# A change to a kernel

A Trainium2 kernel in raw Bass. Each change is traced through the code before it is run; then its result is given, and at the end why.

## The inputs

From the reference program:

~~~python
kernel_name = 'mk_xattn_seq_d1_seqx_r4_661fa9'
~~~

The reference program's inputs, by name, type and shape:

~~~text
x: float32 [32, 256, 256]
ctx_768: float32 [32, 256, 192]
L0_xattn_Wq1: float32 [256, 1024]
L0_xattn_Wk1: float32 [256, 1024]
L0_xattn_Wv1: float32 [256, 1024]
L0_xattn_Wo1: float32 [1024, 256]
L0_xattn_bo1: float32 [256]
L0_xattn_Wq2: float32 [256, 1024]
L0_xattn_Wk2: float32 [192, 1024]
L0_xattn_Wv2: float32 [192, 1024]
L0_xattn_Wo2: float32 [1024, 256]
L0_xattn_bo2: float32 [256]
L0_xattn_Wp: float32 [256, 2048]
L0_xattn_bp: float32 [2048]
L0_xattn_W2: float32 [1024, 256]
L0_xattn_b2: float32 [256]
L0_xattn_g1: float32 [256]
L0_xattn_be1: float32 [256]
L0_xattn_g2: float32 [256]
L0_xattn_be2: float32 [256]
L0_xattn_g3: float32 [256]
L0_xattn_be3: float32 [256]
~~~

## The kernel

This version passes the check below. Parts that the changes do not touch are left out, as marked.

~~~python
from contextlib import ExitStack
import concourse.bass as bass
from concourse import mybir
F32 = mybir.dt.float32
F32R = mybir.dt.float32r
ALU = mybir.AluOpType
ACT = mybir.ActivationFunctionType
AX_X = mybir.AxisListType.X
P = 128
DIM = 256
KT = DIM // P
SEQ = 256
TT = SEQ // P
HEADS = 16
DHEAD = 64
INNER = HEADS * DHEAD
PAIRS = HEADS // 2
CTX = 192
FF = 4 * DIM
EPS = 1e-5
SCALE = DHEAD ** -0.5
HEAD_ROWS = (slice(0, DHEAD), slice(DHEAD, P))
RING = 4
SCORES, EXPS, NORMED, TURNED, LOADED, WEIGHTED, PROJECTED = 1, 2, 3, 4, 6, 6, 8
# ... lines 25 to 31 stand in the diff
def counts(c):
    return not isinstance(c, int) or c > 0
def sequences(nc, eng, n, step):
    def sequence(b, part, stage):
        for p in range(0, PAIRS, 2):
            step(b, p, part, stage)
    sequence(0, FIRST, SELF)
    sequence(1, LOOP, SELF)
    with nc.Fori(2, n - 1, engines=[eng.engine], hint_back_edge=True) as b:
        sequence(b, LOOP, SELF)
    sequence(n - 1, LAST, SELF)
    sequence(n, SEAM, CROSS)
    with nc.Fori(n + 1, 2 * n - 1, engines=[eng.engine], hint_back_edge=True) as b:
        sequence(b, LOOP, CROSS)
    sequence(2 * n - 1, LAST, CROSS)
    for p in range(0, PROJECTED, 2):
        step(2 * n, p, DRAIN, CROSS)
def ahead(part, stage):
    return part in (FIRST, LOOP, SEAM) or part == LAST and stage == SELF
def stage_ahead(part, stage):
    return CROSS if part == LAST else stage
def stage_behind(part, stage):
    return SELF if part == SEAM else stage
def second(b, stage):
    return isinstance(b, int) and b == 1 and stage == SELF
def alive(part, p, lag):
    return p >= lag if part == FIRST else p < lag if part == DRAIN else True
def make_identity(nc, pool, ident, made):
    pool.memset(ident[:], 0.0).then_inc(made, 1)
    pool.wait_ge(made, 1)
    pool.affine_select(out=ident[:], in_=ident[:], compare_op=ALU.not_equal, fill=1.0, base=0,
                       pattern=[[-1, P]], channel_multiplier=1).then_inc(made, 1)
WEIGHTS = ("wq", "wk", "wv", "wo")
W_COLS = KT * INNER
class AttentionWeights:
    def __init__(self, buffer, loaded, hi_ready, lo_ready, sources):
        self.w_hi, self.w_lo, self.w_raw = buffer
# ... lines 69 to 81 left out
    def load(self, sp):
        for w, src in self.sources.items():
            dst = self.raw(w)
            if src.shape[0] == CTX:
                sp.dma_start(dst[:, 0:INNER], src[0:P, :]).then_inc(self.loaded[w], 16)
                sp.dma_start(dst[0:CTX - P, INNER:], src[P:CTX, :]).then_inc(self.loaded[w], 16)
                sp.dma_start(dst[CTX - P:P, INNER:], src[P:CTX, :]).then_inc(self.loaded[w], 16)
            else:
                sp.dma_start(dst.rearrange("p (k n) -> p k n", n=src.shape[1]),
                             src.rearrange("(k p) n -> p k n", p=P)).then_inc(self.loaded[w], 16)
    def split_high(self, act, w):
        act.wait_ge(self.loaded[w], self.count(w))
        act.activation(self.hi(w), self.raw(w), ACT.Copy,
                       scale=SCALE if w == "wq" else 1.0).then_inc(self.hi_ready[w], 1)
    def split_low(self, eng, w):
        eng.wait_ge(self.hi_ready[w], 1)
        if w == "wq":
            eng.scalar_tensor_tensor(self.lo(w), self.raw(w), SCALE, self.hi(w).bitcast(F32),
                                     ALU.mult, ALU.subtract).then_inc(self.lo_ready[w], 1)
        else:
            eng.tensor_tensor(self.lo(w), self.raw(w), self.hi(w).bitcast(F32),
                              ALU.subtract).then_inc(self.lo_ready[w], 1)
WP_PARTS = 4
class FeedForwardWeights:
    def __init__(self, buffer, loaded, hi_ready, lo_ready, wp, w2):
        self.loaded, self.hi_ready, self.lo_ready, self.wp, self.w2 = loaded, hi_ready, lo_ready, wp, w2
        self.hi, self.lo, self.raw = (b[:, 0:3 * W_COLS] for b in buffer)
        self.hi_free, _, self.raw_free = (b[:, 3 * W_COLS:4 * W_COLS] for b in buffer)
        self.wp_hi, self.wp_lo, self.raw_wp = (b[:, 0:2 * W_COLS] for b in buffer)
        self.w2_hi, self.w2_lo, self.raw_w2 = (b[:, 2 * W_COLS:3 * W_COLS] for b in buffer)
    def load(self, sp, i):
        if i < KT:
            sp.dma_start(self.raw_wp.rearrange("p (k n) -> p k n", k=KT)[:, i],
                         self.wp[i * P:(i + 1) * P, :]).then_inc(self.loaded["wp"], 16)
        else:
            sp.dma_start(self.raw_w2.rearrange("p (k n) -> p k n", n=DIM),
# ... lines 118 to 121 left out
    def split_high(self, act, i):
        if i < WP_PARTS:
            act.wait_ge(self.loaded["wp"], 16 * KT)
# ... lines 125 to 127 left out
        act.activation(self.hi[:, c], self.raw[:, c], ACT.Copy).then_inc(self.hi_ready, 1)
    def split_low(self, eng, i):
        eng.wait_ge(self.hi_ready, i + 1)
        c = self.part(i)
        eng.tensor_tensor(self.lo[:, c], self.raw[:, c], self.hi[:, c].bitcast(F32),
                          ALU.subtract).then_inc(self.lo_ready, 1)
GROUP = 2
GT = GROUP * TT
GTOK = GROUP * SEQ
HT = FF // P
DOWN = 2
class FeedForward:
    def __init__(self, nc, es, weights, x_in, bp, b2, gamma, beta):
        def sem(name):
            return es.enter_context(nc.semaphore("ff_" + name))
# ... lines 143 to 148 left out
        self.b2_row = kept("b2", [P, DIM], F32)
        self.gamma_c = kept("gamma", [P, KT], F32)
        self.beta_c = kept("beta", [P, KT], F32)
        self.ident = kept("ident", [P, P], F32)
        self.pause = kept("pause", [P, 1], F32)
        self.minus_half = kept("minus_half", [P, GT], F32)
        self.xt = weights.raw_free.rearrange("p (s t d) -> p s t d", s=2, d=DIM)
        self.h_hi = weights.hi_free.rearrange("p (s k q) -> p s k q", s=2, k=KT)
        with ExitStack() as overlay:
            def sb(name, shape, dt):
                return overlay.enter_context(nc.sbuf_tensor("ff_" + name, shape, dt))
# ... lines 160 to 162 left out
            self.rstd = sb("rstd", [P, GT], F32)
            self.xnorm = sb("xnorm", [P, GT, DIM], F32)
            self.h_t = sb("h_t", [P, KT, GTOK], F32)
            self.h_lo = sb("h_lo", [P, 2, KT, GTOK], F32R)
            self.xres = sb("xres", [P, GT, DIM], F32)
            self.yout = sb("yout", [P, GT, DIM], F32)
# ... lines 169 to 178 left out
        self.xnorm_ready = sem("xnorm_ready")
        self.h_transposed = sem("h_transposed")
        self.h_t_ready = sem("h_t_ready")
        self.h_hi_ready = sem("h_hi_ready")
        self.h_ready = sem("h_ready")
# ... lines 184 to 190 left out
    def load_first(self, sp):
        sp.dma_start(self.xt[:, 0], self.x[0].rearrange("(t p) d -> p t d", p=P)).then_inc(self.x_loaded[0], 16)
    def norm_stats(self, nc, dve, b, parity):
        dve.wait_ge(self.x_loaded[parity], 8 * (b - parity) + 16)
        for t in range(GT):
            nc.vector.bn_stats(self.stats[:, t], self.xt[:, parity, t]).then_inc(self.stats_ready, 1)
# ... lines 197 to 202 left out
    def norm_power(self, pool, b):
        pool.wait_ge(self.var_ready, b + 1)
        if counts(c := b):
            pool.wait_ge(self.xnorm_ready, c)
        pool.tensor_tensor(self.rstd[:], self.var_eps[:], self.minus_half[:], ALU.pow).then_inc(self.rstd_ready, 1)
    def norm_apply(self, nc, dve, b, parity):
        dve.wait_ge(self.rstd_ready, b + 1)
        if counts(c := b):
            dve.wait_ge(self.h_transposed, c)
        for t in range(GT):
            last = nc.vector.tensor_scalar(self.xnorm[:, t], self.xt[:, parity, t], self.meanvar[:, t, 0:1],
                                           self.rstd[:, t:t + 1], ALU.subtract, ALU.mult)
        last.then_inc(self.xnorm_ready, 1)
    def transpose_first(self, nc, pe, banks):
        pe.wait_ge(self.xnorm_ready, 1)
        for k in range(KT):
            for t in range(GT):
                last = nc.tensor.transpose(banks[k][:, t * P:(t + 1) * P], self.xnorm[:, t, k * P:(k + 1) * P],
                                           self.ident[:])
        last.then_inc(self.h_transposed, 1)
    def scale_first(self, act, banks):
        act.wait_ge(self.consts_loaded, 64)
        act.wait_ge(self.h_transposed, 1)
        for k in range(KT):
            last = act.activation(self.h_t[:, k], banks[k][:], ACT.Identity, bias=self.beta_c[:, k:k + 1],
                                  scale=self.gamma_c[:, k:k + 1])
        last.then_inc(self.h_t_ready, 1)
        act.wait_ge(self.h_t_ready, 1)
        act.activation(self.h_hi[:, 0], self.h_t[:], ACT.Copy).then_inc(self.h_hi_ready, 1)
    def low_first(self, nc, dve):
        dve.wait_ge(self.h_hi_ready, 1)
        nc.vector.tensor_tensor(self.h_lo[:, 0], self.h_t[:], self.h_hi[:, 0].bitcast(F32),
                                ALU.subtract).then_inc(self.h_ready, 1)
def attention(nc, tag, x_in, ctx_in, x_out, weights, bo, gamma, beta, ff, y_stored):
    n = x_in[SELF].shape[0]
    with ExitStack() as es:
        def sb(name, shape, dt):
            return es.enter_context(nc.sbuf_tensor(tag + name, shape, dt))
        def bank(name, banks=1):
            return es.enter_context(nc.psum_tensor(tag + name, [P, banks * 512], F32))
# ... lines 243 to 254 stand in the diff
        by_k = [{w: (s.hi(w).rearrange("p (k n) -> p k n", k=KT), s.lo(w).rearrange("p (k n) -> p k n", k=KT))
                 for w in ("wq", "wk", "wv")} for s in weights]
        wo_hi = [s.hi("wo").rearrange("p (k n) -> p k n", k=PAIRS) for s in weights]
        wo_lo = [s.lo("wo").rearrange("p (k n) -> p k n", k=PAIRS) for s in weights]
        gamma_c = sb("gamma", [P, 2, KT], F32)
        beta_c = sb("beta", [P, 2, KT], F32)
        bo_row = sb("bo", [P, 2, DIM], F32)
# ... lines 262 to 264 left out
        xres = sb("xres", [P, TT, DIM], F32)
# ... lines 266 to 268 left out
        rstd = sb("rstd", [P, TT], F32)
        yout = sb("yout", [P, TT, DIM], F32)
        qk_hi = sb("qk_hi", [P, 2, 2 * SEQ], F32R)
        qk_lo = sb("qk_lo", [P, 2, 2 * SEQ], F32R)
        v = sb("v", [P, TT, INNER], F32)
# ... lines 274 to 279 stand in the diff
        row_inv = sb("row_inv", [P, RING, 2 * TT], F32)
        o_hi = sb("o_hi", [P, 2, SEQ], F32R)
        o_lo = sb("o_lo", [P, 2, SEQ], F32R)
# ... lines 283 to 286 left out
        ps_misc = bank("ps_misc")
# ... lines 288 to 294 left out
        ctx_loaded = sem("ctx_loaded")
# ... lines 296 to 300 left out
        centred = sem("centred")
        xnorm_ready = sem("xnorm_ready")
        h_transposed = sem("h_transposed")
# ... lines 304 to 311 stand in the diff
        qk_done = sem("qk_done")
        qk_hi_ready = sem("qk_hi_ready")
        qk_ready = sem("qk_ready")
        v_done = sem("v_done")
        v_ready = sem("v_ready")
# ... lines 317 to 325 left out
        o_hi_ready = sem("o_hi_ready")
        o_ready = sem("o_ready")
        wo_done = sem("wo_done")
# ... lines 329 to 334 stand in the diff
        @block.sync
        def _(sp):
            def load_context(local):
                c = rows(ctx_in[local])
                sp.dma_start(ct[:, :, 0:CTX], c).then_inc(ctx_loaded, 16)
# ... lines 340 to 350 stand in the diff
            def store(b, stage):
                sp.wait_ge(y_added, b + 1)
                sp.dma_start(rows(x_out[stage][b - n * stage]), yout[:]).then_inc(y_stored, 16)
            def store_turn(b, p):
                s = PAIRS * b + p - TURNED
                slot = (p - TURNED) % PAIRS
                sp.wait_ge(turned, s + 1)
                for i in range(QUADS):
# ... lines 359 to 364 stand in the diff
                sp.dma_start(probs_t[:, slot % RING], turns[slot].rearrange("j k i n -> (j k) (i n)")
                             ).then_inc(turn_loaded[slot % RING], 16)
            def step(b, p, part, stage):
# ... lines 368 to 378 stand in the diff
                    sp.wait_ge(v_done, PAIRS // 2 * n)
                    sp.wait_ge(qk_done, PAIRS * n)
                    ff_w.load(sp, p // 2 - 1)
# ... lines 382 to 387 left out
                if part != FIRST and p == 2:
                    if counts(c := 16 * (b - 1)):
                        sp.wait_ge(y_stored, c)
                    load_residual(b - 1, stage_behind(part, stage))
            sp.dma_start(xt[:], rows(x_in[SELF][0])).then_inc(x_loaded, 16)
            weights[SELF].load(sp)
            sequences(nc, sp, n, step)
            store(2 * n - 1, CROSS)
        @block.gpsimd
        def _(pool):
            make_identity(nc, pool, ident, ident_made)
# ... lines 399 to 402 left out
            def norm_power(b):
                pool.wait_ge(meanvar_ready, TT * (b + 1))
                if counts(c := b):
                    pool.wait_ge(xnorm_ready, c)
                pool.tensor_tensor(var_eps[:], meanvar[:, :, 1], eps[:], ALU.add).then_inc(var_ready, 1)
                pool.wait_ge(var_ready, b + 1)
# ... lines 409 to 427 stand in the diff
                pool.tensor_tensor(xres[:], xres[:], bias, ALU.add).then_inc(xres_ready, 1)
            def normalise(b, p):
                s = PAIRS * b + p - NORMED
                slot = (p - NORMED) % RING
                pool.wait_ge(inv_ready, s + 1)
                scale = row_inv[:, slot].unsqueeze(2).to_broadcast([P, 2 * TT, SEQ])
                tile = probs[:, slot % 2].rearrange("p h t k -> p (h t) k")
                pool.tensor_tensor(tile, tile, scale, ALU.mult).then_inc(probs_ready, 1)
            def step(b, p, part, stage):
# ... lines 437 to 439 left out
                if part != FIRST and p == 4:
                    residual(b - 1, stage_behind(part, stage))
                if ahead(part, stage) and p == 2:
                    norm_power(b + 1)
                    norm_apply(b + 1)
                if second(b, stage) and p == 4:
                    weights[CROSS].split_low(pool, "wk")
                if part == LAST and stage == SELF and p == 4:
                    weights[CROSS].split_low(pool, "wo")
                if ahead(part, stage) and p == 6:
                    low_h(b + 1)
                    if stage_ahead(part, stage) == CROSS:
# ... lines 452 to 460 left out
            pool.wait_ge(h_ready, 1)
            weights[SELF].split_low(pool, "wo")
# ... lines 463 to 465 left out
        def _(act):
            with nc.allow_non_contiguous_dma(reason="columns of 128 scales"):
                for stage in (SELF, CROSS):
# ... lines 469 to 472 left out
            for stage in (SELF, CROSS):
                act.dma_start(bo_row[:, stage], bo[stage].partition_broadcast(P)).then_inc(biases_loaded, 16)
            def exps(s, slot, h):
                act.wait_ge(neg_max_ready, 2 * s + h + 1)
                if counts(c := s - 1):
                    act.wait_ge(turned, c)
                for t in range(TT):
                    i = TT * h + t
                    last = act.activation(probs[:, slot % 2, h, t], scores[:, slot % 2, h, t], ACT.Exp,
                                          bias=neg_max[:, slot % 2, i:i + 1],
# ... lines 483 to 493 stand in the diff
            def high_h(b):
                act.wait_ge(h_t_ready, b + 1)
                if counts(c := PAIRS * b):
                    act.wait_ge(qk_done, c)
                if counts(c := PAIRS // 2 * b):
# ... lines 499 to 510 stand in the diff
                if counts(c := PAIRS * (b - 1) + p + 2):
                    act.wait_ge(pv_done, c)
                act.activation(v[:, :, quarter * V_COLS:(quarter + 1) * V_COLS],
                               ps_misc[:].rearrange("p (t n) -> p t n", n=V_COLS), ACT.Copy).then_inc(v_ready, 1)
            def high_o(b, p):
                act.wait_ge(pv_done, PAIRS * b + p - PROJECTED + 2)
                act.activation(o_hi[:].rearrange("p s q -> p (s q)"), ps_o[:], ACT.Copy).then_inc(o_hi_ready, 1)
            def high_parts(g, p):
                act.wait_ge(qk_done, g + 1)
                if counts(c := g - 1):
                    act.wait_ge(scores_done, c)
                act.activation(qk_hi[:, p % 2], ps_qk[:], ACT.Copy).then_inc(qk_hi_ready, 1)
            def step(b, p, part, stage):
                g = PAIRS * b + p
                if alive(part, p, PROJECTED):
                    high_o(b, p)
                if part != DRAIN:
                    high_parts(g, p)
                    copy_v(b, p)
                if alive(part, p, EXPS):
# ... lines 531 to 539 stand in the diff
                    high_parts(g + 1, p + 1)
                if alive(part, p + 1, EXPS):
                    for h in range(2):
                        exps(g + 1 - EXPS, (p + 1 - EXPS) % RING, h)
                if second(b, stage) and p in (0, 2):
                    weights[CROSS].split_high(act, WEIGHTS[p // 2])
                if part == LAST and stage == SELF and p in (0, 2):
                    weights[CROSS].split_high(act, WEIGHTS[2 + p // 2])
# ... lines 548 to 550 left out
                if part == DRAIN and p == 4:
                    ff.scale_first(act, (ps_qk, ps_misc))
            weights[SELF].split_high(act, "wq")
            weights[SELF].split_high(act, "wk")
            act.wait_ge(scales_loaded, 64)
            scale_shift(0, SELF)
            high_h(0)
            weights[SELF].split_high(act, "wv")
            weights[SELF].split_high(act, "wo")
            sequences(nc, act, n, step)
        @block.vector
        def _(dve):
            def norm_stats(b):
                dve.wait_ge(x_loaded, 16 * (b + 1))
                for t in range(TT):
                    nc.vector.bn_stats(stats[:, t], xt[:, t]).then_inc(stats_ready, 1)
                dve.wait_ge(stats_ready, TT * (b + 1))
# ... lines 568 to 576 stand in the diff
                nc.vector.tensor_tensor(yout[:].rearrange("p t d -> p (t d)"), ps_y[:],
# ... lines 578 to 585 stand in the diff
                nc.vector.tensor_reduce(neg_max[:, slot, r], scores[:, slot, h], AX_X, ALU.max,
                                        negate=True).then_inc(neg_max_ready, 1)
            def low_parts(g, p):
                slot = p % 2
                dve.wait_ge(qk_hi_ready, g + 1)
                if counts(c := g - 1):
                    dve.wait_ge(scores_done, c)
                nc.vector.tensor_tensor(qk_lo[:, slot], ps_qk[:], qk_hi[:, slot].bitcast(F32),
                                        ALU.subtract).then_inc(qk_ready, 1)
            def turn(b, p):
                s = PAIRS * b + p - TURNED
                slot = (p - TURNED) % 2
                dve.wait_ge(probs_ready, s + 1)
                if counts(c := stored_count(b, p - TURNED - 2)):
                    dve.wait_ge(turn_stored[slot], c)
                nc.vector.transpose(blocks[:, slot].rearrange("p (j a q) -> p a j q", j=QUADS, q=QUAD),
                                    probs[:, slot].rearrange("p h t (k j q) -> p (h t k) j q", j=QUADS, q=QUAD)
                                    ).then_inc(turned, 1)
            def inverse(b, p):
                s = PAIRS * b + p - NORMED
# ... lines 606 to 608 left out
            def low_o(b, p):
                dve.wait_ge(o_hi_ready, PAIRS // 2 * b + (p - PROJECTED) // 2 + 1)
                nc.vector.tensor_tensor(o_lo[:].rearrange("p s q -> p (s q)"), ps_o[:],
                                        o_hi[:].rearrange("p s q -> p (s q)").bitcast(F32),
                                        ALU.subtract).then_inc(o_ready, 1)
            def step(b, p, part, stage):
                g = PAIRS * b + p
# ... lines 616 to 620 left out
                    turn(b, p)
                if part != DRAIN:
                    low_parts(g, p)
                if part != FIRST and p == 6:
# ... lines 625 to 630 stand in the diff
                    norm_stats(b + 1)
                if alive(part, p, SCORES):
# ... lines 633 to 640 stand in the diff
                    low_context(b + 1 - n)
                if alive(part, p + 1, SCORES):
                    for h in range(2):
                        maxima(g + 1 - SCORES, (p + 1 - SCORES) % 2, h)
                if second(b, stage) and p == 4:
                    weights[CROSS].split_low(nc.vector, "wq")
                if part == LAST and stage == SELF and p == 4:
                    weights[CROSS].split_low(nc.vector, "wv")
# ... lines 649 to 656 left out
            for w in ("wq", "wk", "wv"):
                weights[SELF].split_low(nc.vector, w)
            sequences(nc, dve, n, step)
        @block.tensor
        def _(pe):
            def terms(stage, source_h, w):
                hi, lo = by_k[stage][w]
                if source_h:
                    for k in range(KT):
                        yield h_hi[:, k], hi[:, k]
                        yield h_hi[:, k], lo[:, k]
                    for k in range(KT):
                        yield h_lo[:, k], hi[:, k]
                else:
                    yield c_hi[:, 0], hi[:, 0]
                    yield c_hi[:, 0], lo[:, 0]
                    yield c_hi[:, 1], hi[:, 1]
                    yield c_hi[:, 1], lo[:, 1]
                    yield c_lo[:], hi[:, 0]
            def project_pair(out, p, stage, source_h, w, h_count=None, c_count=None):
                passes = list(terms(stage, source_h, w))
                for i, (a, m) in enumerate(passes):
                    if h_count is not None and i == 2 * KT:
                        pe.wait_ge(h_ready, h_count)
                    if c_count is not None and i == len(passes) - 1:
                        pe.wait_ge(c_lo_ready, c_count)
                    last = nc.tensor.matmul(out, m[:, p * P:(p + 1) * P], a, start=i == 0, stop=i == len(passes) - 1)
                return last
            def project_v(b, p, part, stage):
# ... lines 686 to 695 stand in the diff
                for t in range(TT):
                    for j, (a, m) in enumerate(passes):
                        last = nc.tensor.matmul(ps_misc[:, t * V_COLS:(t + 1) * V_COLS], a[:, t * P:(t + 1) * P],
# ... lines 699 to 721 stand in the diff
                    pe.wait_ge(qk_ready, c)
                if part in (FIRST, SEAM) and p == 0:
                    pe.wait_ge(weights[stage].lo_ready["wq"], 1)
                project_pair(ps_qk[:, 0:SEQ], p, stage, True, "wq", b + 1 if p == 0 else None)
                if part in (FIRST, SEAM) and p == 0:
                    pe.wait_ge(weights[stage].lo_ready["wk"], 1)
                first = stage == CROSS and p == 0
                if first:
                    pe.wait_ge(c_packed_ready, b - n + 1)
                project_pair(ps_qk[:, SEQ:2 * SEQ], p, stage, stage == SELF, "wk",
                             c_count=b - n + 1 if first else None).then_inc(qk_done, 1)
            def score(b, p):
                s = PAIRS * b + p - SCORES
                slot = (p - SCORES) % 2
                pe.wait_ge(qk_ready, s + 1)
                if counts(c := 2 * (s - 1)):
                    pe.wait_ge(exps_done, c)
                passes = ((qk_hi, qk_hi), (qk_lo, qk_hi), (qk_hi, qk_lo))
                for i, (q, k) in enumerate(passes):
                    for t in range(TT):
                        for h in range(2):
                            rows = HEAD_ROWS[h]
                            last = nc.tensor.matmul(scores[:, slot, h, t], q[rows, slot, t * P:(t + 1) * P],
                                                    k[rows, slot, SEQ:2 * SEQ], start=i == 0 and t == 0,
                                                    stop=i == len(passes) - 1 and t == TT - 1,
                                                    skip_group_check=True)
                last.then_inc(scores_done, 1)
            def weigh(b, p):
                q = (p - WEIGHTED) % PAIRS
                seq = b if p >= WEIGHTED else b - 1
                pe.wait_ge(v_ready, PAIRS // 2 * seq + q // 2 + 1)
                if counts(c := PAIRS // 2 * b + (p - WEIGHTED) // 2):
                    pe.wait_ge(o_ready, c)
                slot = (p - WEIGHTED) % RING
                pe.wait_ge(turn_loaded[slot], 16 * (PAIRS // RING * b + (p - WEIGHTED) // RING + 1))
                turned_t = probs_t[:, slot].rearrange("p (i h t k q) -> p h k t i q", h=2, t=TT, k=TT, q=QUAD)
                half = q % 2
                for k in range(TT):
                    for h in range(2):
                        c = (2 * q + h) * DHEAD
                        last = nc.tensor.matmul(
                            ps_o[DHEAD * h:DHEAD * (h + 1), half * SEQ:(half + 1) * SEQ],
                            v[:, k, c:c + DHEAD], turned_t[:, h, k], start=k == 0 and half == 0,
                            stop=k == TT - 1 and half == 1, skip_group_check=True)
                last.then_inc(pv_done, 1)
            def project_out(b, p, stage):
                q = p % PAIRS
                if q == 0:
                    pe.wait_ge(weights[stage].lo_ready["wo"], 1)
                pe.wait_ge(o_ready, PAIRS // 2 * b + (p - PROJECTED) // 2 + 1)
                for t in range(TT):
                    for i, (a, m) in enumerate(((o_hi, wo_hi[stage]), (o_lo, wo_hi[stage]),
                                                (o_hi, wo_lo[stage]))):
                        last = nc.tensor.matmul(ps_y[:, t * DIM:(t + 1) * DIM], a[:, q % 2, t * P:(t + 1) * P],
                                                m[:, q], start=q == 0 and t == 0 and i == 0,
                                                stop=q == PAIRS - 1 and t == TT - 1 and i == 2,
                                                skip_group_check=True)
                last.then_inc(wo_done, 1)
            def step(b, p, part, stage):
                if part != DRAIN:
                    project_qk(b, p, part, stage)
                    project_v(b, p, part, stage)
                for pair in (p, p + 1):
                    if alive(part, pair, PROJECTED):
# ... lines 786 to 795 stand in the diff
                    if alive(part, pair, SCORES):
                        score(b, pair)
                for pair in (p, p + 1):
# ... lines 799 to 805 stand in the diff
    x_in, weights = f.x, f.weights
    with ExitStack() as es:
        def bank(name, banks=1):
            return es.enter_context(nc.psum_tensor(tag + name, [P, banks * 512], F32))
        def sem(name):
            return es.enter_context(nc.semaphore(tag + name))
        wp_hi = weights.wp_hi.rearrange("p (k n) -> p k n", k=KT)
        wp_lo = weights.wp_lo.rearrange("p (k n) -> p k n", k=KT)
        w2_hi = weights.w2_hi.rearrange("p (k n) -> p k n", n=DIM)
        w2_lo = weights.w2_lo.rearrange("p (k n) -> p k n", n=DIM)
        bp_c, b2_row, gamma_c, beta_c, ident = f.bp_c, f.b2_row, f.gamma_c, f.beta_c, f.ident
        xt, xres, xnorm, yout = f.xt, f.xres, f.xnorm, f.yout
        h_t, h_hi, h_lo = f.h_t, f.h_hi, f.h_lo
# ... lines 819 to 823 left out
        y_stored = sem("y_stored")
        xres_ready = sem("xres_ready")
        x_loaded, xnorm_ready, h_transposed = f.x_loaded, f.xnorm_ready, f.h_transposed
        h_t_ready, h_hi_ready, h_ready = f.h_t_ready, f.h_hi_ready, f.h_ready
# ... lines 828 to 836 left out
        def rows(group):
            return group.rearrange("(t p) d -> p t d", p=P)
        def groups(eng, step):
            for j in range(HT):
                step(0, 0, j, FIRST)
# ... lines 842 to 852 left out
        def _(sp):
            def load(b, parity):
                if counts(c := b - 1):
                    sp.wait_ge(xnorm_ready, c)
                    sp.wait_ge(xres_ready, c)
                sp.dma_start(xt[:, parity], rows(x_in[b])).then_inc(x_loaded[parity], 16)
            def store(b):
                sp.wait_ge(y_added, 2 * (b + 1))
                sp.dma_start(rows(x_out[b]), yout[:]).then_inc(y_stored, 16)
            sp.wait_ge(before, before_count)
# ... lines 863 to 875 left out
        def _(pool):
            def residual(b, parity):
                pool.wait_ge(x_loaded[parity], 8 * (b - parity) + 16)
                if counts(c := 2 * b):
                    pool.wait_ge(y_added, c)
                if counts(c := 16 * b):
                    pool.wait_ge(y_stored, c)
                bias = b2_row[:].unsqueeze(1).to_broadcast([P, GT, DIM])
                pool.tensor_tensor(xres[:], xt[:, parity], bias, ALU.add).then_inc(xres_ready, 1)
            pool.wait_ge(f.consts_loaded, 64)
            residual(0, 0)
            f.norm_power(pool, 1)
            with pool.Fori(1, n - 1, 2) as b:
                for parity in (1, 0):
                    residual(b + 1 - parity, parity)
                    f.norm_power(pool, b + 2 - parity)
            residual(n - 1, 1)
        @block.scalar
        def _(act):
            act.wait_ge(f.consts_loaded, 64)
            def step(b, parity, j, part):
# ... lines 897 to 901 left out
                if counts(c := i - 1):
# ... lines 903 to 906 left out
                if counts(c := i - 1):
                    act.wait_ge(down_done, c)
                act.activation(u_hi[:, slot], gated[:, slot], ACT.Copy).then_inc(u_hi_ready, 1)
            groups(act, step)
        @block.vector
        def _(dve):
            def scale_shift(b):
                dve.wait_ge(h_transposed, b + 1)
                for k in range(KT):
                    last = nc.vector.tensor_scalar(h_t[:, k], ps_ht[:, k * GTOK:(k + 1) * GTOK], gamma_c[:, k:k + 1],
                                                   beta_c[:, k:k + 1], ALU.mult, ALU.add)
                last.then_inc(h_t_ready, 1)
            def split_h(b, parity):
                dve.wait_ge(h_t_ready, b + 1)
                if counts(c := HT * (b - 1)):
                    dve.wait_ge(a_done, c)
                nc.vector.tensor_copy(h_hi[:, parity], h_t[:]).then_inc(h_hi_ready, 1)
                dve.wait_ge(h_hi_ready, b + 1)
                nc.vector.tensor_tensor(h_lo[:, parity], h_t[:], h_hi[:, parity].bitcast(F32),
                                        ALU.subtract).then_inc(h_ready, 1)
            dve.wait_ge(f.consts_loaded, 64)
            def step(b, parity, j, part):
                i = HT * b + j
                slot = j % 2
                if part != DRAIN:
                    dve.wait_ge(a_done, i + 1)
                    dve.wait_ge(gelu_ready, i + 1)
                    if counts(c := i - 1):
# ... lines 935 to 937 left out
                if j == DOWN - 1 and part != FIRST:
# ... lines 939 to 946 left out
                if part != DRAIN:
                    dve.wait_ge(u_hi_ready, i + 1)
                    if counts(c := i - 1):
                        dve.wait_ge(down_done, c)
                    nc.vector.tensor_tensor(u_lo[:, slot], gated[:, slot], u_hi[:, slot].bitcast(F32),
                                            ALU.subtract).then_inc(u_ready, 1)
                if part in (FIRST, LOOP):
# ... lines 954 to 963 left out
        def _(pe):
            def transpose_h(b):
                pe.wait_ge(xnorm_ready, b + 1)
                if counts(c := b):
                    pe.wait_ge(h_t_ready, c)
                for k in range(KT):
                    for t in range(GT):
                        last = nc.tensor.transpose(ps_ht[:, k * GTOK + t * P:k * GTOK + (t + 1) * P],
                                                   xnorm[:, t, k * P:(k + 1) * P], ident[:])
                last.then_inc(h_transposed, 1)
            def up(out, column, parity, done):
                passes = [t for k in range(KT) for t in ((wp_hi, h_hi, k), (wp_hi, h_lo, k), (wp_lo, h_hi, k))]
                for i, (w, h, k) in enumerate(passes):
                    last = nc.tensor.matmul(out, w[:, k, column:column + P], h[:, parity, k], start=i == 0, stop=i == 5)
                last.then_inc(done, 1)
            def step(b, parity, j, part):
                i = HT * b + j
                slot = j % 2
                if part != DRAIN:
                    pe.wait_ge(h_ready, b + 1)
                    if part == FIRST and j == 0:
                        pe.wait_ge(weights.lo_ready, WP_PARTS + 1)
                    if counts(c := i - 1):
                        pe.wait_ge(gelu_ready, c)
                    up(ps_gate[slot][:], FF + j * P, parity, gate_done)
                    if counts(c := i - 1):
                        pe.wait_ge(gated_ready, c)
                    up(ps_a[slot][:], j * P, parity, a_done)
                if alive(part, j, DOWN):
                    q = (j - DOWN) % HT
                    pe.wait_ge(u_ready, i - DOWN + 1)
                    if q == 0:
                        if counts(c := 2 * b):
                            pe.wait_ge(y_added, c)
                    for t in range(GT):
                        for s, (a, m) in enumerate(((u_hi, w2_hi), (u_lo, w2_hi), (u_hi, w2_lo))):
                            last = nc.tensor.matmul(ps_y[:, t * DIM:(t + 1) * DIM], a[:, q % 2, t * P:(t + 1) * P],
# ... lines 1001 to 1003 left out
                    last.then_inc(down_done, 1)
                if part in (FIRST, LOOP) and j == 4:
# ... lines 1006 to 1011 left out
def block_program(nc, a, out):
    x1 = nc.dram_tensor("after_self_attention", a["x"].shape, F32).ap()
    x2 = nc.dram_tensor("after_cross_attention", a["x"].shape, F32).ap()
    w = {k[len(_W):]: v for k, v in a.items() if k.startswith(_W)}
    with ExitStack() as es:
# ... lines 1017 to 1025 left out
        def attention_weights(tag, buffer, names):
            return AttentionWeights(buffer, sems(tag + "loaded", WEIGHTS), sems(tag + "hi_ready", WEIGHTS),
# ... lines 1028 to 1033 left out
        y_stored = es.enter_context(nc.semaphore("y_stored"))
# ... lines 1035 to 1038 left out
def kernel(**inputs):
# ... lines 1040 to 1044 left out
    for name in _INS:
        arrays["in_" + name] = np.ascontiguousarray(inputs[name])
        aps[name] = nc.dram_tensor("in_" + name, arrays["in_" + name].shape, F32, kind="ExternalInput").ap()
    out = nc.dram_tensor("out", arrays["in_x"].shape, F32, kind="ExternalOutput").ap()
# ... lines 1049 to 1051 left out
~~~

## The check

Each version is built for the chip and then run in the instruction-level simulator with its race detector on. The run must end, and the outputs must be finite and agree with the reference within bounds. A version can fail by a data race, a semaphore race, a deadlock, NaN or inf, wrong values, a read of memory that it has not written, or a refusal by the build. The simulator fills memory that was never written with NaN and refuses most reads of bytes that still belong to an earlier tile.

## Change 1, to the kernel above

~~~diff
--- before.py
+++ after.py
@@ -25,7 +25,8 @@
 QUAD = 32
 QUADS = P // QUAD
 TURN = 2 * TT * TT * QUAD
-TURN_CONTEXT, TURN_H = 2, 4
+TURN_CONTEXT, TURN_X = 2, 4
+X_TURN = TT * KT * QUAD
 V_COLS = INNER // 4
 FIRST, LOOP, LAST, DRAIN, SEAM = range(5)
 SELF, CROSS = range(2)
@@ -243,12 +244,11 @@
         def sem(name):
             return es.enter_context(nc.semaphore(tag + name))
         xt = sb("xt", [P, TT, DIM], F32)
-        xnorm = sb("xnorm", [P, TT, DIM], F32)
         h_t = sb("h_t", [P, KT, SEQ], F32)
         h_hi = sb("h_hi", [P, KT, SEQ], F32R)
         h_lo = sb("h_lo", [P, KT, SEQ], F32R)
         ct = sb("ct", [P, TT, DIM], F32)
-        c_t = sb("c_t", [P, KT, SEQ], F32)
+        c_t = sb("c_t", [P, QUADS * X_TURN], F32)
         c_hi = sb("c_hi", [P, KT, SEQ], F32R)
         c_lo = sb("c_lo", [P, SEQ], F32R)
         ident, ff_w = ff.ident, ff.weights
@@ -274,6 +274,10 @@
         probs = sb("probs", [P, 2, 2, TT, SEQ], F32)
         blocks = sb("blocks", [P, 2, QUADS * TURN], F32)
         probs_t = sb("probs_t", [P, RING, QUADS * TURN], F32)
+        x_blocks = sb("x_blocks", [P, QUADS * X_TURN], F32)
+        x_back = sb("x_back", [P, QUADS * X_TURN], F32)
+        x_turns = nc.dram_tensor(tag + "x_turns", [QUADS, QUAD, QUADS, X_TURN], F32).ap()
+        c_turns = nc.dram_tensor(tag + "c_turns", [QUADS, QUAD, QUADS, X_TURN], F32).ap()
         turns = nc.dram_tensor(tag + "turns", [PAIRS, QUADS, QUAD, QUADS, TURN], F32).ap()
         neg_max = sb("neg_max", [P, 2, 2 * TT], F32)
         row_sum = sb("row_sum", [P, RING, 2 * TT], F32)
@@ -304,8 +308,12 @@
         h_t_ready = sem("h_t_ready")
         h_hi_ready = sem("h_hi_ready")
         h_ready = sem("h_ready")
-        c_transposed = sem("c_transposed")
-        c_t_ready = sem("c_t_ready")
+        x_turned = sem("x_turned")
+        x_turn_stored = sem("x_turn_stored")
+        x_back_loaded = sem("x_back_loaded")
+        c_turned = sem("c_turned")
+        c_turn_stored = sem("c_turn_stored")
+        c_back_loaded = sem("c_back_loaded")
         c_hi_ready = sem("c_hi_ready")
         c_packed_ready = sem("c_packed_ready")
         c_lo_ready = sem("c_lo_ready")
@@ -329,6 +337,10 @@
         y_added = sem("y_added")
         def rows(seq):
             return seq.rearrange("(t p) d -> p t d", p=P)
+        def by_token(buffer):
+            return buffer.rearrange("p (i t k q) -> p k t i q", i=QUADS, t=TT, k=KT)
+        def tokens(rows):
+            return rows.rearrange("p (t i q) -> p t i q", t=TT, i=QUADS)
         def stored_count(b, q):
             return 16 * QUADS * (PAIRS // 2 * b + q // 2 + 1)
         block = es.enter_context(nc.Block())
@@ -340,11 +352,14 @@
                 sp.dma_start(ct[:, :, CTX:DIM], c[:, :, P:CTX]).then_inc(ctx_loaded, 16)
             def load_next(b, stage):
                 local = b - n * stage
-                sp.wait_ge(xnorm_ready, b)
+                if isinstance(b, int) and b == 1:
+                    sp.wait_ge(h_transposed, 1)
+                else:
+                    sp.wait_ge(x_turned, b - 1)
                 sp.dma_start(xt[:], rows(x_in[stage][local])).then_inc(x_loaded, 16)
                 if stage == CROSS:
                     if counts(local):
-                        sp.wait_ge(c_transposed, local)
+                        sp.wait_ge(c_turned, local)
                     load_context(local)
             def load_residual(b, stage):
                 sp.dma_start(xres[:], rows(x_in[stage][b - n * stage])).then_inc(residual_loaded, 16)
@@ -359,6 +374,23 @@
                     sp.dma_start(turns[slot, :, :, i].rearrange("j k n -> k j n"),
                                  blocks[QUAD * i:QUAD * (i + 1), slot % 2].rearrange("k (j n) -> k j n", j=QUADS)
                                  ).then_inc(turn_stored[slot % 2], 16)
+            def store_bands(buffer, bands, stored):
+                for i in range(QUADS):
+                    sp.dma_start(bands[:, :, i].rearrange("j k n -> k j n"),
+                                 buffer[QUAD * i:QUAD * (i + 1)].rearrange("k (j n) -> k j n", j=QUADS)
+                                 ).then_inc(stored, 16)
+            def store_context(local):
+                sp.wait_ge(c_turned, local + 1)
+                store_bands(x_blocks, c_turns, c_turn_stored)
+            def store_x(b):
+                sp.wait_ge(x_turned, b)
+                store_bands(x_blocks, x_turns, x_turn_stored)
+            def load_context_back(local):
+                sp.wait_ge(c_turn_stored, 16 * QUADS * (local + 1))
+                sp.dma_start(c_t[:], c_turns.rearrange("j k i n -> (j k) (i n)")).then_inc(c_back_loaded, 16)
+            def load_x_back(b):
+                sp.wait_ge(x_turn_stored, 16 * QUADS * b)
+                sp.dma_start(x_back[:], x_turns.rearrange("j k i n -> (j k) (i n)")).then_inc(x_back_loaded, 16)
             def load_turn(b, p):
                 slot = (p - LOADED) % PAIRS
                 sp.wait_ge(turn_stored[slot % 2], stored_count(b, p - LOADED))
@@ -368,11 +400,20 @@
                 for pair in (p, p + 1):
                     if alive(part, pair, LOADED):
                         load_turn(b, pair)
+                context = ahead(part, stage) and stage_ahead(part, stage) == CROSS
                 if ahead(part, stage) and p == 0:
                     load_next(b + 1, stage_ahead(part, stage))
+                if context and p == TURN_CONTEXT + 2:
+                    load_context_back(b + 1 - n)
+                if ahead(part, stage) and p == TURN_X + 2:
+                    load_x_back(b + 1)
                 for pair in (p, p + 1):
                     if alive(part, pair, TURNED):
                         store_turn(b, pair)
+                if context and p == TURN_CONTEXT:
+                    store_context(b + 1 - n)
+                if ahead(part, stage) and p == TURN_X:
+                    store_x(b + 1)
                 if part == FIRST and p == 2:
                     weights[CROSS].load(sp)
                 if part == SEAM and p >= 2:
@@ -409,19 +450,18 @@
                 pool.tensor_tensor(rstd[:], var_eps[:], minus_half[:], ALU.pow).then_inc(rstd_ready, 1)
             def norm_apply(b):
                 pool.wait_ge(rstd_ready, b + 1)
-                if counts(c := b):
-                    pool.wait_ge(h_transposed, c)
                 mean = meanvar[:, :, 0:1].to_broadcast([P, TT, DIM])
-                pool.tensor_tensor(xnorm[:], xt[:], mean, ALU.subtract).then_inc(centred, 1)
+                pool.tensor_tensor(xt[:], xt[:], mean, ALU.subtract).then_inc(centred, 1)
                 pool.wait_ge(centred, b + 1)
-                pool.tensor_tensor(xnorm[:], xnorm[:], rstd[:].unsqueeze(2).to_broadcast([P, TT, DIM]),
+                pool.tensor_tensor(xt[:], xt[:], rstd[:].unsqueeze(2).to_broadcast([P, TT, DIM]),
                                    ALU.mult).then_inc(xnorm_ready, 1)
             def low_h(b):
                 pool.wait_ge(h_hi_ready, b + 1)
                 pool.tensor_tensor(h_lo[:], h_t[:], h_hi[:].bitcast(F32), ALU.subtract).then_inc(h_ready, 1)
             def low_context(local):
                 pool.wait_ge(c_hi_ready, local + 1)
-                pool.tensor_tensor(c_lo[:], c_t[:, 0], c_hi[:, 0].bitcast(F32), ALU.subtract).then_inc(c_lo_ready, 1)
+                pool.tensor_tensor(tokens(c_lo[:]), by_token(c_t[:])[:, 0], tokens(c_hi[:, 0].bitcast(F32)),
+                                   ALU.subtract).then_inc(c_lo_ready, 1)
             def residual(b, stage):
                 pool.wait_ge(residual_loaded, 16 * (b + 1))
                 bias = bo_row[:, stage].unsqueeze(1).to_broadcast([P, TT, DIM])
@@ -483,11 +523,16 @@
                                           accum_out=row_sum[:, slot, i:i + 1])
                 last.then_inc(exps_done, 1)
             def scale_shift(b, stage):
-                act.wait_ge(h_transposed, b + 1)
-                if counts(c := b):
-                    act.wait_ge(h_ready, c)
+                first = isinstance(b, int) and b == 0
+                if first:
+                    act.wait_ge(h_transposed, 1)
+                else:
+                    act.wait_ge(x_back_loaded, 16 * b)
+                    act.wait_ge(h_ready, b)
                 for k in range(KT):
-                    last = act.activation(h_t[:, k], ps_misc[:, k * SEQ:(k + 1) * SEQ], ACT.Identity,
+                    out, source = ((h_t[:, k], ps_misc[:, k * SEQ:(k + 1) * SEQ]) if first else
+                                   (tokens(h_t[:, k]), by_token(x_back[:])[:, k]))
+                    last = act.activation(out, source, ACT.Identity,
                                           bias=beta_c[:, stage, k:k + 1],
                                           scale=gamma_c[:, stage, k:k + 1])
                 last.then_inc(h_t_ready, 1)
@@ -499,12 +544,14 @@
                     act.wait_ge(v_done, c)
                 act.activation(h_hi[:], h_t[:], ACT.Copy).then_inc(h_hi_ready, 1)
             def high_context(b):
-                act.wait_ge(c_t_ready, b - n + 1)
+                act.wait_ge(c_back_loaded, 16 * (b - n + 1))
                 if counts(c := PAIRS * b):
                     act.wait_ge(qk_done, c)
                 if counts(c := PAIRS // 2 * b):
                     act.wait_ge(v_done, c)
-                act.activation(c_hi[:], c_t[:], ACT.Copy).then_inc(c_hi_ready, 1)
+                for k in range(KT):
+                    last = act.activation(tokens(c_hi[:, k]), by_token(c_t[:])[:, k], ACT.Copy)
+                last.then_inc(c_hi_ready, 1)
             def copy_v(b, p):
                 quarter = p // 2
                 act.wait_ge(v_done, PAIRS // 2 * b + quarter + 1)
@@ -531,9 +578,8 @@
                     for h in range(2):
                         exps(g - EXPS, (p - EXPS) % RING, h)
                 if part != DRAIN:
-                    if ahead(part, stage) and p == TURN_H:
+                    if ahead(part, stage) and p == 6:
                         scale_shift(b + 1, stage_ahead(part, stage))
-                    if ahead(part, stage) and p == 6:
                         high_h(b + 1)
                         if stage_ahead(part, stage) == CROSS:
                             high_context(b + 1)
@@ -568,9 +614,21 @@
                 nc.vector.memset(pause[:], 0.0)
                 for t in range(TT):
                     nc.vector.bn_aggr(meanvar[:, t], stats[:, t]).then_inc(meanvar_ready, 1)
-            def context_copy(local):
-                dve.wait_ge(c_transposed, local + 1)
-                nc.vector.tensor_copy(c_t[:].rearrange("p k q -> p (k q)"), ps_misc[:]).then_inc(c_t_ready, 1)
+            def turn_rows(rows, turned_rows):
+                nc.vector.transpose(x_blocks[:].rearrange("p (j a q) -> p a j q", j=QUADS, q=QUAD),
+                                    rows.rearrange("p t (k j q) -> p (t k) j q", j=QUADS, q=QUAD)
+                                    ).then_inc(turned_rows, 1)
+            def turn_context(b):
+                dve.wait_ge(ctx_loaded, 32 * (b - n + 1))
+                dve.wait_ge(x_turn_stored, 16 * QUADS * (b - 1))
+                turn_rows(ct[:], c_turned)
+            def turn_x(b, stage):
+                dve.wait_ge(xnorm_ready, b + 1)
+                if stage == CROSS:
+                    dve.wait_ge(c_turn_stored, 16 * QUADS * (b - n + 1))
+                elif counts(c := 16 * QUADS * (b - 1)):
+                    dve.wait_ge(x_turn_stored, c)
+                turn_rows(xt[:], x_turned)
             def output(b):
                 dve.wait_ge(wo_done, PAIRS * (b + 1))
                 dve.wait_ge(xres_ready, b + 1)
@@ -578,8 +636,8 @@
                                         xres[:].rearrange("p t d -> p (t d)"), ALU.add).then_inc(y_added, 1)
             def low_context(local):
                 dve.wait_ge(c_hi_ready, local + 1)
-                nc.vector.tensor_tensor(c_hi[64:P, 1], c_t[64:P, 1], c_hi[64:P, 1].bitcast(F32),
-                                        ALU.subtract).then_inc(c_packed_ready, 1)
+                nc.vector.tensor_tensor(tokens(c_hi[64:P, 1]), by_token(c_t[64:P])[:, 1],
+                                        tokens(c_hi[64:P, 1].bitcast(F32)), ALU.subtract).then_inc(c_packed_ready, 1)
             def maxima(s, slot, h):
                 r = slice(TT * h, TT * h + TT)
                 dve.wait_ge(scores_done, s + 1)
@@ -625,6 +683,10 @@
                     output(b - 1)
                 if alive(part, p + 1, TURNED):
                     turn(b, p + 1)
+                if ahead(part, stage) and p == TURN_CONTEXT and stage_ahead(part, stage) == CROSS:
+                    turn_context(b + 1)
+                if ahead(part, stage) and p == TURN_X:
+                    turn_x(b + 1, stage_ahead(part, stage))
                 if alive(part, p + 1, NORMED):
                     inverse(b, p + 1)
                 if ahead(part, stage) and p == 2:
@@ -633,8 +695,6 @@
                     maxima(g - SCORES, (p - SCORES) % 2, 0)
                 if part != DRAIN:
                     low_parts(g + 1, p + 1)
-                if ahead(part, stage) and p == TURN_CONTEXT and stage_ahead(part, stage) == CROSS:
-                    context_copy(b + 1 - n)
                 if alive(part, p, SCORES):
                     maxima(g - SCORES, (p - SCORES) % 2, 1)
                 if ahead(part, stage) and p == 6 and stage_ahead(part, stage) == CROSS:
@@ -686,10 +746,8 @@
                 quarter = p // 2
                 if counts(c := PAIRS // 2 * b + quarter):
                     pe.wait_ge(v_ready, c)
-                if ahead(part, stage) and p == TURN_CONTEXT + 2 and stage_ahead(part, stage) == CROSS:
-                    pe.wait_ge(c_t_ready, b + 2 - n)
-                if ahead(part, stage) and p == TURN_H + 2:
-                    pe.wait_ge(h_t_ready, b + 2)
+                if part == FIRST and p == 0:
+                    pe.wait_ge(h_t_ready, 1)
                 if part in (FIRST, SEAM) and p == 0:
                     pe.wait_ge(weights[stage].lo_ready["wv"], 1)
                 passes = list(terms(stage, stage == SELF, "wv"))
@@ -699,23 +757,13 @@
                                                 m[:, quarter * V_COLS:(quarter + 1) * V_COLS],
                                                 start=j == 0, stop=j == len(passes) - 1)
                 last.then_inc(v_done, 1)
-            def transposes(src, done):
+            def transpose_first():
+                pe.wait_ge(xnorm_ready, 1)
                 for k in range(KT):
                     for t in range(TT):
                         last = nc.tensor.transpose(ps_misc[:, k * SEQ + t * P:k * SEQ + (t + 1) * P],
-                                                   src[:, t, k * P:(k + 1) * P], ident[:])
-                last.then_inc(done, 1)
-            def transpose_h(b, stage):
-                pe.wait_ge(xnorm_ready, b + 1)
-                if counts(c := PAIRS // 2 * b - 1):
-                    pe.wait_ge(v_ready, c)
-                if stage == CROSS:
-                    pe.wait_ge(c_t_ready, b - n + 1)
-                transposes(xnorm, h_transposed)
-            def transpose_context(b):
-                pe.wait_ge(ctx_loaded, 32 * (b - n + 1))
-                pe.wait_ge(v_ready, PAIRS // 2 * b - 2)
-                transposes(ct, c_transposed)
+                                                   xt[:, t, k * P:(k + 1) * P], ident[:])
+                last.then_inc(h_transposed, 1)
             def project_qk(b, p, part, stage):
                 pe.wait_ge(h_hi_ready, b + 1)
                 if counts(c := PAIRS * b + p):
@@ -786,10 +834,6 @@
                         project_out(b, pair, stage_behind(part, stage))
                 if part != DRAIN:
                     project_qk(b, p + 1, part, stage)
-                if ahead(part, stage) and p == TURN_CONTEXT and stage_ahead(part, stage) == CROSS:
-                    transpose_context(b + 1)
-                if ahead(part, stage) and p == TURN_H:
-                    transpose_h(b + 1, stage_ahead(part, stage))
                 if part == DRAIN and p == 4:
                     ff.transpose_first(nc, pe, (ps_qk, ps_misc))
                 for pair in (p, p + 1):
@@ -799,7 +843,7 @@
                     if alive(part, pair, WEIGHTED):
                         weigh(b, pair)
             pe.wait_ge(ident_made, 2)
-            transpose_h(0, SELF)
+            transpose_first()
             sequences(nc, pe, n, step)
 def feed_forward(nc, tag, f, x_out, before, before_count):
     n = f.x.shape[0]
~~~

### Trace

1. Diff, in order.
- Constants: `TURN_X = 4`, `X_TURN = 128`.
- `xnorm` goes. `c_t` becomes `[P, 512]`, still 2048 bytes. `x_blocks` and `x_back` are added (2048 bytes each), with DRAM scratch `x_turns` and `c_turns`.
- Semaphores: two removed, six added. View helpers `by_token` and `tokens` are added.
- SP: `load_next` has new waits. `store_context`, `store_x`, `load_context_back` and `load_x_back` are added.
- Pool: normalises in place in `xt`. `low_context` uses views.
- Act: `scale_shift` reads `x_back` and moves to p 6. `high_context` reads `c_t` through views.
- DVE: `turn_context` and `turn_x` replace `context_copy`.
- PE: transposes go except the first, and `project_v` waits change.

2. Is the layout right? The DVE transpose works on 32×32 blocks, as the Trainium skill's VectorE page says. Input `p (t k) j q` of partition band i gives `x_blocks[32i+r, j, (t k), q]` = token 32i+q of tile t, feature 128k+32j+r. The store writes `[j, r, i, n]`, and the load reads `(j k) (i n)`. So partition 32j+r holds `(i t k q)`, and `by_token(...)[:, k]` yields t, i, q, matching `tokens` (128t+32i+q). Example: i=3, t=1, k=1, q=5 sits at 384+64+32+5=485 and goes to column 229. All four i bands are stored before the load, so every scratch byte is written. Operands have at most three free dims. Both SBUF inputs of the sliced DVE op start at partition 64.

3. Can `xt` be overwritten early or normalised early? Pool's `norm_apply(b)` waits `rstd_ready`, which follows `meanvar_ready`, which DVE issues after waiting `stats_ready`; the bn_stats reads are over. The second in-place op waits `centred`. `load_next(1)` waits `h_transposed` 1, raised by the PE's read of `xt`. `load_next(2)` waits `x_turned` 1, raised by `turn_x(1)`. `load_next(n)` waits n-1. The old `xnorm_ready` wait also protected `meanvar`; `turn_x(b-1)` waits `xnorm_ready` b, so it is still implied.

4. `x_blocks` has one slot for two kinds of turn. For SELF b=1 the count is 0, so no wait. For b=2, `x_turn_stored` 64 means store_x(1) landed. For b=n, `turn_context(n)` waits 64(n-1), which is store_x(n-1). Then `turn_x(n, CROSS)` waits `c_turn_stored` 64, the store of local 0. `turn_context(n+1)` waits 64n. Each wait is for a full total; the next group of four DMAs cannot start before a later DVE turn, so no other increments meet it. That satisfies the Trainium skill's DMA rule that only the full count shows landing.

5. Could the scratch or `x_back` be rewritten while in use? store_x(b+1) needs `turn_x(b+1)`. DVE earlier ran `low_parts` of sequence b, which waits `qk_hi_ready`, after `qk_done`, after PE's `h_hi_ready` b+1, after Act's `scale_shift(b)`, which waited `x_back_loaded` 16b and then read `x_back`. Both are free. For `c_turns` the route is `c_back_loaded`, `high_context`, `c_hi_ready`, then DVE's `low_context`.

6. `c_t` has three readers: Act, DVE and Pool. Before `turn_context(b+1)` at p 2, PE at p 0 of sequence b waited `c_packed_ready` and `c_lo_ready`, then raised `qk_done`, which reached DVE through `low_parts`. So all readers of local b-n precede `c_turned`, hence the stores and the reload. `h_t`: `scale_shift(b)` waits `h_ready` b, after Pool's last read. Split `c_hi` writes still increment on the last one.

7. `ps_misc` lost waits. Act now reads a transpose there only for sequence 0. PE's `project_v` at FIRST, p 0, waits `h_t_ready` 1 after that read. Later quarters wait `v_ready` 4b+quarter. No later transpose writes the bank until the feed-forward one, which the diff leaves alone.

8. Deadlock? Act at p 6 blocks on `x_back_loaded` 16(b+1). SP issues that load at p 6, after load_turn(6) and (7), whose stored pairs come from SP step 4; the ring slot's previous user is weighed at PE step 2. The load needs store_x at SP step 4, hence `turn_x` in DVE step 4. That follows turn(b,5), which needs probs_ready for s=1, normalised at Pool step 4, after Pool's step 2 `norm_apply`. So `xnorm_ready` b+2 needs nothing later. For context: DVE step 2, SP step 2 store, SP step 4 reload, Act step 6. No step waits forward. SP's output wait on `y_added` is among or after the left-out lines, later than the reload in the step.

9. The feed-forward overlay may alias the shifted attention buffers, since `xnorm` no longer pads them. `ff.xnorm` (4096 bytes after small tensors) would now touch `h_t` and a little of `h_hi`; `ff.h_t` and `ff.h_lo` fall on `h_hi`, `h_lo`, `ct`, `c_t` and the start of `c_hi`. The call sites of the ff norm are left out. PE's `transpose_first` is at DRAIN p 4. Act and DVE writes after it follow every PE read of those buffers. For the earlier DVE write, `low_parts` of the last pair has seen the final `qk_done`. Nothing printed shows an unordered reuse.

10. Space: net growth is 2048 bytes. Printed attention tensors before the change sum to about 76832 bytes, but the weight buffers' allocation is left out, so the total cannot be formed. Dropping `xnorm` offsets half of the addition. Six new semaphores against two removed is minor next to the 256 on the core, of which some are reserved.

11. The riskiest access is the reuse of `x_blocks` by both turns, closed by `dve.wait_ge(c_turn_stored, 16 * QUADS * (b - n + 1))` and its `x_turn_stored` twins. No fault was found; what remains is the unseen space total and overlay call sites. The forecast is a pass.

Verdict before the run: it passes the check (chance of passing: 85 in 100).

### Result

The version failed with a data race.

~~~text
RaceCondition: Single-core race (core 0)
WRITE(ff_xres) without proper synchronization with prior op READ(at_yout) that updates y_stored to 1024, but this WRITE only waited on y_stored >= 1008. The prior op is SDMA packets on HWDGE queue of SP (qSPDynamicHW) engines 0,1,2,3,4,5,6,7,8,9,10,11,12,13,14,15 (#3310 on engine 0).
Prior Instruction I-708 :  SP DMACopy wait:S[at_y_added]>=64 out=[dt.float32@after_cross_attention_set+2031616:[[256, 128], [32768, 2], [1, 256]]] in=[dt.float32@at_yout_set:[[512, 128], [256, 2], [1, 256]]] queue=qSPDynamicHW mode=Copy oob_is_err=True cce_op=AluOpType.bypass single_packet=False ant_dge_precooked=True  update:S[y_stored]+=16
Current Instruction I-6106 :  PL TensorTensor wait:S[ff_x_loaded0]>=16 out=[dt.float32@ff_xres_set:[[1024, 128], [1, 1024]]] in=[dt.float32@w_raw0_set+6144:[[8192, 128], [1, 1024]], dt.float32@ff_b2_set:[[256, 128], [0, 4], [1, 256]]] op=AluOpType.add  update:S[ff_xres_ready]++1
~~~

## Trying a fix

The message says Pool's first `ff_xres` write overlaps `at_yout` while the final output DMA reads it. That DMA raises `y_stored` to 1024; Pool's history reaches only 1008, the 16 * (2n - 1) wait before the last residual load. `x_loaded` does not cover the final store. The overlay puts `ff.xres` after small tensors and 4096 + 4096 + 8192 bytes, so it ends just past 20480. Deleting `xnorm` moved `yout` down 2048 bytes: printed tensors before it fell from 21536 bytes to 19488, plus small left-out ones. Hence the overlap. The repair must restore the distance. Allocating `x_back`, also 2048 bytes, in the old `xnorm` slot does this for every later tensor through `probs_t`; a new Pool wait would order only `ff_xres`.

~~~diff
--- before.py
+++ after.py
@@ -245,4 +245,5 @@
             return es.enter_context(nc.semaphore(tag + name))
         xt = sb("xt", [P, TT, DIM], F32)
+        x_back = sb("x_back", [P, QUADS * X_TURN], F32)
         h_t = sb("h_t", [P, KT, SEQ], F32)
         h_hi = sb("h_hi", [P, KT, SEQ], F32R)
@@ -276,5 +277,4 @@
         probs_t = sb("probs_t", [P, RING, QUADS * TURN], F32)
         x_blocks = sb("x_blocks", [P, QUADS * X_TURN], F32)
-        x_back = sb("x_back", [P, QUADS * X_TURN], F32)
         x_turns = nc.dram_tensor(tag + "x_turns", [QUADS, QUAD, QUADS, X_TURN], F32).ap()
         c_turns = nc.dram_tensor(tag + "c_turns", [QUADS, QUAD, QUADS, X_TURN], F32).ap()
~~~

`yout` returns to its old offset, above `ff.xres`, and the space total is that of the failing build. The new overlap is `ff.xnorm` on `x_back`. Act's last read of `x_back` precedes `h_hi_ready` for sequence 2n-1 and every later `qk_hi_ready`, which DVE waits for in `low_parts`; that orders a DVE write in the drain. Left-out call sites and a fault hidden behind the first remain modest risks. Chance of passing: 88 in 100.

The patched version passed the check.

The run confirms that moving `yout` clear of `ff.xres` cures the reported race; no chip run was made. The change is kept whole, but the protection is still distance, not a wait. `ff.yout` still overlaps `yout`; its ordering is not printed.

"from 21536 bytes to 19488" misses the printed 8-byte `rstd`: 21544 to 19496. "would order only `ff_xres`" is false: a wait there also orders Pool's later work. "The repair must restore the distance" is too strong: a wait by Pool for `y_stored` to reach 1024, ahead of `residual(0, 0)`, would also order the reported write.

## Why change 1 failed

The rule, from the check's race detector: a write must be ordered after the last read of the same bytes. Before the change no wait kept Pool's `residual(0, 0)` off the last store's source; about 1048 bytes of address distance did, by the printed tensors. Deleting `xnorm` moved `yout` down by 2048 bytes, which is more than that distance. A chip could be harmed: the Trainium skill's DMA page says only the full increment shows completion, so `after_cross_attention` could be stored wrong (not run).

The trace in hindsight. Step 9 went wrong. It rightly asked about aliasing, but listed only `ff.xnorm`, `ff.h_t` and `ff.h_lo`, then closed with "Nothing printed shows an unordered reuse". It never placed `ff.xres` or `ff.yout`, though both are printed in the overlay, and never held Pool's `residual(0, 0)`, which skips its `y_added` and `y_stored` waits at b = 0, against SP's `store(2 * n - 1, CROSS)`.

Its placement fits only the half of `ff.h_lo` that `low_first` writes. By the printed shapes the whole buffer spans 8192 bytes and covers all of `c_hi` and `c_lo` and part of `bo`. It also considered compute readers only, though the endangered reader is a DMA.

Step 10's 76832 bytes recounts to 77000; its net growth of 2048 is right, and the patched version keeps it. Step 11 repeats the missed closure by naming `x_blocks` as the riskiest access.

To carry over. When a change removes, adds, resizes or moves a buffer in an allocation that a later phase's overlay aliases, add up both layouts again in full and check each newly overlapping pair, with DMA stores still in flight at the phase boundary counted as readers.
